# Filler matmuls that keep the tensor engine busy while the first group's score maxima run alone

A Trainium2 kernel in raw Bass, reviewed for correctness before it was run.

## The reference

~~~python
import numpy as np
import jax
import jax.numpy as jnp
def _softmax(x, axis=-1):
    return jax.nn.softmax(x, axis=axis)
def _gelu(x):
    return jax.nn.gelu(x, approximate=True)
def _silu(x):
    return jax.nn.silu(x)
def _sigmoid(x):
    return jax.nn.sigmoid(x)
def _layernorm(x, axis=-1, eps=1e-05):
    m = jnp.mean(x, axis=axis, keepdims=True)
    v = jnp.var(x, axis=axis, keepdims=True)
    return (x - m) / jnp.sqrt(v + eps)
def _scatter_add(tgt, idx, src, axis=0):
    return tgt.at[idx].add(src)
def _segment_sum(src, seg, n):
    return jax.ops.segment_sum(src, seg, n)
kernel_name = 'mk_decoder_postln_d1_seqx_r8_f3f241'
def setup_inputs(seed: int=0):
    np.random.seed(seed)
    _w = jnp.asarray
    def _rec_inputs():
        import jax
        import jax.numpy as jnp
        _rk = jax.random.key(seed)
        x = 0.0001212 + 1 * jax.random.normal(jax.random.fold_in(_rk, 1), (4, 256, 256), jnp.float32)
        _lenS = 256 - jax.random.randint(jax.random.fold_in(_rk, 7), (4,), 0, max(1, 256 // 4) + 1, jnp.int32)
        _lenS2 = 256 - jax.random.randint(jax.random.fold_in(_rk, 8), (4,), 0, max(1, 256 // 4) + 1, jnp.int32)
        _ctx_2048P = jax.random.normal(jax.random.fold_in(_rk, 11), (4, 16, 256), jnp.float32)
        _ctx_2048c = jax.random.dirichlet(jax.random.fold_in(_rk, 511), 0.3 * jnp.ones((16,), jnp.float32), (4, 256))
        _ctx_2048t = jnp.einsum('bsk,bkd->bsd', _ctx_2048c, _ctx_2048P)
        _ctx_2048t = _ctx_2048t * jax.lax.rsqrt(jnp.mean(jnp.square(_ctx_2048t)) + 1e-12) * 0.953939
        ctx_2048 = 0.000173663 + 1.0001 * (_ctx_2048t + 0.3 * jax.random.normal(jax.random.fold_in(_rk, 611), (4, 256, 256), jnp.float32))
        return (x, ctx_2048)
    x, ctx_2048 = _rec_inputs()
    def _L0_attn_setup():
        import jax, jax.numpy as jnp
        import numpy as np
        D_MODEL = 256
        N_HEADS = 32
        N_KV_HEADS = 8
        D_K = D_MODEL // N_HEADS
        REPS = N_HEADS // N_KV_HEADS
        B, S = (2, 256)
        key = jax.random.key(seed)
        ks = jax.random.split(key, 6)
        sd = 1.0 / np.sqrt(D_MODEL)
        return {'x': jax.random.normal(ks[0], (B, S, D_MODEL), jnp.float32), 'Wq': jax.random.normal(ks[1], (D_MODEL, N_HEADS * D_K), jnp.float32) * sd, 'bq': jnp.zeros((N_HEADS * D_K,), jnp.float32), 'Wk': jax.random.normal(ks[2], (D_MODEL, N_KV_HEADS * D_K), jnp.float32) * sd, 'bk': jnp.zeros((N_KV_HEADS * D_K,), jnp.float32), 'Wv': jax.random.normal(ks[3], (D_MODEL, N_KV_HEADS * D_K), jnp.float32) * sd, 'bv': jnp.zeros((N_KV_HEADS * D_K,), jnp.float32), 'Wo': jax.random.normal(ks[4], (N_HEADS * D_K, D_MODEL), jnp.float32) * sd, 'bo': jnp.zeros((D_MODEL,), jnp.float32)}
    _L0_attn_all = _L0_attn_setup()
    _L0_attn_in = {k: v for k, v in _L0_attn_all.items() if k in ('Wq', 'bq', 'Wk', 'bk', 'Wv', 'bv', 'Wo', 'bo')}
    del _L0_attn_all
    def _L0_xattn_setup():
        import jax, jax.numpy as jnp
        import numpy as np
        B_DIM, T_DIM, C_DIM = (16, 128, 256)
        def _wkv(w, u, k, v):
            Bn, Tn, Cn = k.shape
            NEG_INF = jnp.float32(-1e+38)
            def step(carry, kv_t):
                p, q, o = carry
                kt, vt = kv_t
                no = jnp.maximum(o, u + kt)
                A = jnp.exp(o - no)
                E = jnp.exp(u + kt - no)
                y = (A * p + E * vt) / (A * q + E)
                no2 = jnp.maximum(w + o, kt)
                A2 = jnp.exp(w + o - no2)
                E2 = jnp.exp(kt - no2)
                return ((A2 * p + E2 * vt, A2 * q + E2, no2), y)
            init = (jnp.zeros((Bn, Cn), k.dtype), jnp.zeros((Bn, Cn), k.dtype), jnp.full((Bn, Cn), NEG_INF, k.dtype))
            kT = jnp.moveaxis(k, 1, 0)
            vT = jnp.moveaxis(v, 1, 0)
            _, yT = jax.lax.scan(step, init, (kT, vT))
            return jnp.moveaxis(yT, 0, 1)
        key = jax.random.key(seed)
        k1, k2, k3, k4 = jax.random.split(key, 4)
        w = -jnp.exp(jax.random.normal(k1, (C_DIM,), jnp.float32))
        u = jax.random.normal(k2, (C_DIM,), jnp.float32)
        k = jax.random.normal(k3, (B_DIM, T_DIM, C_DIM), jnp.float32)
        v = jax.random.normal(k4, (B_DIM, T_DIM, C_DIM), jnp.float32)
        return {'B': B_DIM, 'T': T_DIM, 'C': C_DIM, 'w': w, 'u': u, 'k': k, 'v': v}
    _L0_xattn_all = _L0_xattn_setup()
    _L0_xattn_in = {k: v for k, v in _L0_xattn_all.items() if k in ('w', 'u')}
    del _L0_xattn_all
    def _L0_ffn_setup():
        import jax, jax.numpy as jnp
        import numpy as np
        HID = 256
        INTER = 1024
        NEXP = 8
        TOPK = 2
        EPS = 1e-05
        def _mock_fused_moe(x, selected_experts, routing_weights, expert_weight):
            y = jnp.einsum('bsh,hd->bsd', x, expert_weight)
            scale = routing_weights.sum(axis=-1, keepdims=True)
            return y * scale
        key = jax.random.key(seed)
        ks = jax.random.split(key, 6)
        s = lambda fan_in: 1.0 / np.sqrt(fan_in)
        return {'hidden_states': jax.random.normal(ks[0], (4, 512, HID), dtype=jnp.float32), 'gate_w': jax.random.uniform(ks[1], (HID, NEXP), jnp.float32, -s(HID), s(HID)), 'up_w': jax.random.uniform(ks[2], (HID, INTER), jnp.float32, -s(HID), s(HID)), 'down_w': jax.random.uniform(ks[3], (INTER, HID), jnp.float32, -s(INTER), s(INTER)), 'expert_weight': jax.random.normal(ks[4], (HID, HID), dtype=jnp.float32), 'ln_gamma': jnp.ones((HID,), jnp.float32), 'ln_beta': jnp.zeros((HID,), jnp.float32)}
    _L0_ffn_all = _L0_ffn_setup()
    _L0_ffn_in = {k: v for k, v in _L0_ffn_all.items() if k in ('gate_w', 'up_w', 'down_w', 'expert_weight', 'ln_gamma', 'ln_beta')}
    del _L0_ffn_all
    return {'x': x, 'ctx_2048': ctx_2048, 'L0_attn_Wq': _L0_attn_in['Wq'], 'L0_attn_bq': _L0_attn_in['bq'], 'L0_attn_Wk': _L0_attn_in['Wk'], 'L0_attn_bk': _L0_attn_in['bk'], 'L0_attn_Wv': _L0_attn_in['Wv'], 'L0_attn_bv': _L0_attn_in['bv'], 'L0_attn_Wo': _L0_attn_in['Wo'], 'L0_attn_bo': _L0_attn_in['bo'], 'L0_xattn_w': _L0_xattn_in['w'], 'L0_xattn_u': _L0_xattn_in['u'], 'L0_ffn_gate_w': _L0_ffn_in['gate_w'], 'L0_ffn_up_w': _L0_ffn_in['up_w'], 'L0_ffn_down_w': _L0_ffn_in['down_w'], 'L0_ffn_expert_weight': _L0_ffn_in['expert_weight'], 'L0_ffn_ln_gamma': _L0_ffn_in['ln_gamma'], 'L0_ffn_ln_beta': _L0_ffn_in['ln_beta']}
def reference(x, ctx_2048, L0_attn_Wq, L0_attn_bq, L0_attn_Wk, L0_attn_bk, L0_attn_Wv, L0_attn_bv, L0_attn_Wo, L0_attn_bo, L0_xattn_w, L0_xattn_u, L0_ffn_gate_w, L0_ffn_up_w, L0_ffn_down_w, L0_ffn_expert_weight, L0_ffn_ln_gamma, L0_ffn_ln_beta):
    import jax
    import jax.numpy as jnp
    def _L0_attn_ref(x, Wq, bq, Wk, bk, Wv, bv, Wo, bo):
        import jax, jax.numpy as jnp
        import numpy as np
        D_MODEL = 256
        N_HEADS = 32
        N_KV_HEADS = 8
        D_K = D_MODEL // N_HEADS
        REPS = N_HEADS // N_KV_HEADS
        B, S = (2, 256)
        b, s, _ = x.shape
        Q = (x @ Wq + bq).reshape(b, s, N_HEADS, D_K).transpose(0, 2, 1, 3)
        K = (x @ Wk + bk).reshape(b, s, N_KV_HEADS, D_K).transpose(0, 2, 1, 3)
        V = (x @ Wv + bv).reshape(b, s, N_KV_HEADS, D_K).transpose(0, 2, 1, 3)
        K = jnp.repeat(K, REPS, axis=1)
        V = jnp.repeat(V, REPS, axis=1)
        scores = jnp.einsum('bhqd,bhkd->bhqk', Q, K) / jnp.sqrt(jnp.float32(D_K))
        attn = jax.nn.softmax(scores, axis=-1)
        out = jnp.einsum('bhqk,bhkd->bhqd', attn, V)
        out = out.transpose(0, 2, 1, 3).reshape(b, s, N_HEADS * D_K)
        return out @ Wo + bo
    def _L0_xattn_ref(B, T, C, w, u, k, v):
        import jax, jax.numpy as jnp
        import numpy as np
        B_DIM, T_DIM, C_DIM = (16, 128, 256)
        def _wkv(w, u, k, v):
            Bn, Tn, Cn = k.shape
            NEG_INF = jnp.float32(-1e+38)
            def step(carry, kv_t):
                p, q, o = carry
                kt, vt = kv_t
                no = jnp.maximum(o, u + kt)
                A = jnp.exp(o - no)
                E = jnp.exp(u + kt - no)
                y = (A * p + E * vt) / (A * q + E)
                no2 = jnp.maximum(w + o, kt)
                A2 = jnp.exp(w + o - no2)
                E2 = jnp.exp(kt - no2)
                return ((A2 * p + E2 * vt, A2 * q + E2, no2), y)
            init = (jnp.zeros((Bn, Cn), k.dtype), jnp.zeros((Bn, Cn), k.dtype), jnp.full((Bn, Cn), NEG_INF, k.dtype))
            kT = jnp.moveaxis(k, 1, 0)
            vT = jnp.moveaxis(v, 1, 0)
            _, yT = jax.lax.scan(step, init, (kT, vT))
            return jnp.moveaxis(yT, 0, 1)
        return _wkv(w, u, k, v)
    def _L0_ffn_ref(hidden_states, gate_w, up_w, down_w, expert_weight, ln_gamma, ln_beta):
        import jax, jax.numpy as jnp
        import numpy as np
        HID = 256
        INTER = 1024
        NEXP = 8
        TOPK = 2
        EPS = 1e-05
        def _mock_fused_moe(x, selected_experts, routing_weights, expert_weight):
            y = jnp.einsum('bsh,hd->bsd', x, expert_weight)
            scale = routing_weights.sum(axis=-1, keepdims=True)
            return y * scale
        residuals = hidden_states
        logits = jnp.einsum('bsh,he->bse', hidden_states, gate_w)
        routing_weights, selected_experts = jax.lax.top_k(logits, TOPK)
        h = jnp.einsum('bsh,hi->bsi', residuals, up_w)
        h = jnp.square(jax.nn.relu(h))
        shared_out = jnp.einsum('bsi,ih->bsh', h, down_w)
        moe_out = _mock_fused_moe(hidden_states, selected_experts, routing_weights, expert_weight)
        y = shared_out + moe_out
        mu = y.mean(axis=-1, keepdims=True)
        var = jnp.mean(jnp.square(y - mu), axis=-1, keepdims=True)
        return (y - mu) * jax.lax.rsqrt(var + EPS) * ln_gamma + ln_beta
    x = _layernorm(x + _L0_attn_ref(x, L0_attn_Wq, L0_attn_bq, L0_attn_Wk, L0_attn_bk, L0_attn_Wv, L0_attn_bv, L0_attn_Wo, L0_attn_bo), axis=-1)
    x = _layernorm(x + _L0_xattn_ref(4, 256, 256, L0_xattn_w, L0_xattn_u, x, ctx_2048), axis=-1)
    x = _layernorm(x + _L0_ffn_ref(x, L0_ffn_gate_w, L0_ffn_up_w, L0_ffn_down_w, L0_ffn_expert_weight, L0_ffn_ln_gamma, L0_ffn_ln_beta), axis=-1)
    return x
_drawn_inputs = setup_inputs
def setup_inputs(seed=0):
    import zlib
    import numpy as np
    out = dict(_drawn_inputs(seed))
    spreads = {'L0_attn_bq': (0.0, 0.679),
     'L0_attn_bk': (0.0, 0.8),
     'L0_attn_bv': (0.0, 0.1),
     'L0_attn_bo': (0.0, 0.1),
     'L0_ffn_ln_gamma': (1.0, 0.2),
     'L0_ffn_ln_beta': (0.0, 0.1)}
    factors = {}
    for name, (base, spread) in spreads.items():
        noise = np.random.default_rng([zlib.crc32(name.encode()), seed]).standard_normal(out[name].shape)
        drawn = base * np.exp(spread * noise) if base else spread * noise
        out[name] = jnp.asarray(drawn.astype(out[name].dtype))
    for name, factor in factors.items():
        out[name] = (out[name] * factor).astype(out[name].dtype)
    return out
~~~

## The kernel before

This version passed the check below.

Parts that the change does not touch are left out, as marked.

~~~python
import concourse.bass as bass
from concourse import mybir
from contextlib import ExitStack
import numpy as np
def decoder_layer(nc, x, x_cols, ctx_cols, w_qk, w_post, up_w, down_w, out):
    fp32, bf16 = mybir.dt.float32, mybir.dt.bfloat16
    ALU = mybir.AluOpType
    ACT = mybir.ActivationFunctionType
    AX = mybir.AxisListType.X
    B, T, D = out.shape
    P = 128
    TT = T // P
    CT = D // P
    HD = 8
    KVD = 64
    NG = KVD // HD
    REP = D // KVD
    GS = 4
    NSET = NG // GS
    HS = GS * REP
    PARTS = 3
    HT = 2
    HALF = P // HT
    HH = HS // HT
    JH = GS // HT
    BLOCKS = [(0, 0), (0, 1), (1, 0), (0, 2), (1, 1), (2, 0)]
    SCALE = float(np.float32(1.0) / np.sqrt(np.float32(HD)))
    NI = 8
    NE = 8
    EPS = 1e-5
    NEG = -1e38
    ONE_PAIR = 1.0 + 2.0 ** -9 - 2.0 ** -16
    UNITS = 16
    PERIOD = TT * UNITS
    GROUPS = TT * B
    CHUNKS = [(b, (h,)) for b in range(B) for h in range(TT)]
    NC = len(CHUNKS)
    WIDE = sum(b < B - 1 for b, tiles in CHUNKS)
    PAIRING = 15
    AT = {
# ... lines 41 to 140 left out
        "re0": (360, 535, 677, 747, 898, 1046, 1147, 1235),
        "re2": (368, 558, 672, 748, 873, 1047, 1155, 1247),
        "re3": (377, 543, 700, 763, 864, 1048, 1154, 1248),
        "re1": (400, 540, 683, 740, 865, 1050, 1141, 1231),
        "ex0": (404, 546, 693, 772, 903, 1065, 1163, 1236),
        "den0": (405, 564, 704, 798, 919, 1085, 1165, 1245),
        "den1": (406, 570, 705, 799, 920, 1089, 1166, 1246),
        "nv0": (407, 574, 694, 796, 928, 1084, 1164, 1244),
        "ex1": (417, 559, 707, 807, 932, 1074, 1169, 1249),
        "yd0": (418, 580, 714, 808, 933, 1090, 1172, 1254),
        "num0": (421, 601, 749, 811, 931, 1114, 1170, 1251),
        "yd1": (426, 581, 728, 849, 975, 1097, 1179, 1262),
        "nv1": (431, 617, 786, 856, 1007, 1091, 1184, 1250),
        "num1": (435, 606, 750, 812, 953, 1115, 1171, 1255),
        "yn0": (436, 618, 780, 826, 954, 1117, 1185, 1257),
        "ln": (442, 602, 729, 850, 976, 1098, 1180, 1266),
        "rx": (443, 603, 730, 853, 1014, 1105, 1191, 1267),
        "unit": (453, 621, 731, 862, 1015, 1119, 1194, 1275),
        "yn1": (454, 634, 787, 857, 1008, 1118, 1186, 1259),
        "raw": (455, 635, 788, 870, 1016, 1143, 1192, 1274),
        "y": (480, 636, 789, 872, 1030, 1144, 1195, 1276),
        "yt": (483, 645, 790, 875, 1036, 1152, 1207, 1285),
        "h2": (485, 646, 804, 888, 1053, 1153, 1208, 1286),
        "st1": (486, 647, 805, 889, 1054, 1160, 1209, 1287),
        "var1": (501, 655, 806, 890, 1055, 1161, 1210, 1288),
        "pow1": (502, 658, 815, 891, 1082, 1167, 1223, 1289),
        "nor1": (511, 669, 828, 900, 1083, 1168, 1224, 1290),
        "x2": (512, 676, 833, 917, 1103, 1175, 1229, 1298),
        "x2_e": (515, 684, 843, 918, 1104, 1176, 1230, 1300),
        "expert0": (527, -1, 1019, -1, 1125, -1, 1292, -1),
        "tp0": (552, -1, 1020, -1, 1126, -1, 1310, -1),
        "eo0": (553, -1, 1028, -1, 1132, -1, 1311, -1),
        "x2b": (554, 670, 1148, 1196, 1232, 1233, 1234, 1297),
        "up0": (572, 723, 897, 934, 1156, 1182, 1268, 1306),
        "up1": (573, 738, 914, 949, 1157, 1199, 1269, 1307),
        "re_0": (579, 744, 916, 950, 1158, 1201, 1270, 1317),
        "sq0": (585, 779, 939, 951, 1187, 1212, 1271, 1321),
        "up2": (591, 761, 846, 965, 1173, 1222, 1242, 1308),
        "up3": (592, 771, 859, 966, 1177, 1238, 1243, 1319),
        "re_1": (612, 791, 869, 985, 1178, 1241, 1261, 1325),
        "sq1": (644, 817, 940, 1094, 1211, 1260, 1294, 1326),
        "down0_0": (648, -1, 1037, -1, 1206, -1, 1293, -1),
        "down0_1": (673, -1, 1038, -1, 1213, -1, 1295, -1),
        "down0_2": (674, -1, 1063, -1, 1214, -1, 1296, -1),
        "down0_3": (675, -1, 1064, -1, 1215, -1, 1299, -1),
        "h3": (687, 845, 1077, 1120, 1221, 1284, 1312, 1340),
        "expert1": (-1, 688, -1, 992, -1, 1252, -1, 1301),
        "st2": (689, 866, 1086, 1123, 1263, 1291, 1313, 1341),
        "tp1": (-1, 709, -1, 993, -1, 1253, -1, 1323),
        "eo1": (-1, 721, -1, 1018, -1, 1256, -1, 1324),
        "down1_0": (-1, 792, -1, 1078, -1, 1272, -1, 1322),
        "down1_1": (-1, 822, -1, 1092, -1, 1279, -1, 1328),
        "down1_2": (-1, 823, -1, 1109, -1, 1280, -1, 1329),
        "down1_3": (-1, 835, -1, 1110, -1, 1281, -1, 1336),
        "var2": (868, 899, 1087, 1124, 1264, 1309, 1314, 1342),
        "pow2": (896, 952, 1088, 1133, 1265, 1315, 1320, 1343),
        "nor2": (912, 973, 1093, 1197, 1277, 1316, -1, -1),
        "h4": (927, 1056, 1151, 1198, 1278, 1318, 1333, 1345),
        "st3": (977, 1057, 1188, 1237, 1302, 1330, 1334, 1346),
        "var3": (984, 1058, 1189, 1239, 1303, 1331, 1335, 1347),
        "pow3": (1039, 1059, 1190, 1240, 1304, 1332, 1338, 1348),
        "nor3": (1040, 1066, 1219, 1282, 1305, 1337, 1339, 1350),
        "store": (1049, 1258, 1273, 1283, 1327, 1344, 1349, 1351),
    }
    WARM = 8
    TICKS = range(max(max(v) for v in AT.values()) + 1)
    SQ_POOL = ()
    LOAD_AFTER = (0, 0, 0, 0, 0, 12, 24, 0, 0, 40, 0, 0, 0, 0)
    PARCELS = ((0,), (1,))
    NP = len(PARCELS)
    SCORE_MAX, SCORE_EXP, MAX_OF, EXP_OF = ({tick: n for n, tick in enumerate(AT[name])}
                                            for name in ("score_max", "score_exp", "max", "exp"))
    def before(p, batches=1):
        return max([q + 1 for q in range(p) if CHUNKS[q][0] <= CHUNKS[p][0] - batches
                    and set(CHUNKS[q][1]) & set(CHUNKS[p][1])], default=0)
    def chunk_of(b, tile):
        return next(p for p, (batch, tiles) in enumerate(CHUNKS) if batch == b and tile in tiles)
    def columns_of(p):
        tiles = CHUNKS[p][1]
        return slice(tiles[0] * P, (tiles[-1] + 1) * P)
    def width(p):
        return P * len(CHUNKS[p][1])
    def up_count(p):
        return NI * width(p) // (2 * T)
    DOWN_PARTS = 4
    ectx = ExitStack()
    with ectx:
        def sb(name, shape, dt=fp32):
            return ectx.enter_context(nc.sbuf_tensor(name, shape, dt))
        def ps(name, shape, dt=fp32):
            return ectx.enter_context(nc.psum_tensor(name, shape, dt))
        def sem(name):
            return ectx.enter_context(nc.semaphore(name))
        def flat(ap):
            return ap.rearrange("p a b -> p (a b)")
        qk_sb = sb("qk_sb", [P, w_qk.shape[1]])
        post_sb = sb("post_sb", [P, w_post.shape[1]])
        up_sb = sb("up_sb", [P, CT, NI * P])
        down_sb = sb("down_sb", [P, NI, D])
        def columns(packed, at, n):
            return packed[:, at:at + n]
        KV_COLS = CT * 2 * KVD + NSET + 1
        wkv_cols = columns(qk_sb, 0, CT * 2 * KVD).rearrange("p (c n) -> p c n", c=CT)
        wq_cols = columns(qk_sb, KV_COLS, CT * D).rearrange("p (c n) -> p c n", c=CT)
        bq_sb = columns(qk_sb, CT * 2 * KVD, NSET)
        bkv_sb = columns(qk_sb, CT * 2 * KVD + NSET, 1)
        wo_sb = columns(post_sb, 0, CT * D).rearrange("p (c n) -> p c n", c=CT)
        expert_sb = columns(post_sb, CT * D, CT * (D + NE)).rearrange("p (c n) -> p c n", c=CT)
        VECS = CT * (2 * D + NE)
        bo_sb = columns(post_sb, VECS, D)
        gamma_sb = columns(post_sb, VECS + D, D)
        beta_sb = columns(post_sb, VECS + 2 * D, D)
        decay_sb = columns(post_sb, VECS + 3 * D, CT)
        bonus_sb = columns(post_sb, VECS + 3 * D + CT, CT)
        ident = sb("ident", [P, P])
        ident_bf = sb("ident_bf", [P, P], bf16)
        minus_half = sb("minus_half", [P, TT])
        x_in = [sb(f"x_in{b}", [P, TT, D]) for b in range(B)]
        x_t = [sb(f"x_t{b}", [P, CT, T]) for b in range(B)]
        ctx_t = [sb(f"ctx_t{b}", [P, CT, T]) for b in range(B)]
        q_parts = [sb(f"q_parts{i}", [P, PARTS, NSET, T], bf16) for i in range(2)]
        k_parts = [sb(f"k_parts{i}", [KVD, PARTS, T], bf16) for i in range(2)]
        kv_rest = [sb(f"kv_rest{i}", [2 * KVD, T]) for i in range(2)]
        k_rest, v_t = [kv[0:KVD] for kv in kv_rest], [kv[KVD:2 * KVD] for kv in kv_rest]
        q_rows = [sb(f"q_rows{b}", [P, NSET, HH, T], bf16) for b in range(B)]
        k_rows = [sb(f"k_rows{b}", [P, NSET * JH, T], bf16) for b in range(B)]
        sel_q = flat(up_sb[:, :, :]).bitcast(bf16)[:, 0:PARTS * P * HD].rearrange("p (a x i r) -> p a x i r", a=PARTS, x=HH, r=HD)
        sel_k = flat(down_sb[:, :, :]).bitcast(bf16)[0:KVD, 0:PARTS * KVD * HD] \
            .rearrange("p (a x i r) -> p a x i r", a=PARTS, x=NSET * JH, r=HD)
        one_row = sb("one_row", [P, 1])
        v_cols = [sb(f"v_cols{b}", [P, TT * NSET, GS * 32 + HS]) for b in range(B)]
# ... lines 272 to 275 left out
        max_t = sb("max_t", [P, NSET, P], bf16)
        probs = [sb(f"probs{i}", [P, REP * P]) for i in range(8)]
        heads_t = [sb(f"heads_t{i}", [P, REP * P]) for i in range(2)]
        inv_sum = sb("inv_sum", [P, NSET, REP * GS])
        att = sb("att", [P, TT, CT, P])
        att_t = sb("att_t", [P, CT, T])
# ... lines 282 to 314 left out
        ps_max = [ps(f"ps_max{i}", [P, 2, T]) for i in range(2)]
        ps_exp = [ps(f"ps_exp{i}", [P, REP * P]) for i in range(2)]
        ps_heads = [ps(f"ps_heads{i}", [P, REP * P]) for i in range(2)]
        ps_a = ps("ps_a", [P, 2 * T])
        ps_b = ps("ps_b", [P, 2 * T])
# ... lines 320 to 344 left out
        s_sel_zero, s_sel_q, s_sel_k, s_one_row = sem("s_sel_zero"), sem("s_sel_q"), sem("s_sel_k"), sem("s_one_row")
        s_ksel, s_krow0, s_qsel, s_qrow0 = sem("s_ksel"), sem("s_krow0"), sem("s_qsel"), sem("s_qrow0")
        s_krows = [sem(f"s_krows{b}") for b in range(B)]
        s_max_mm = sem("s_max_mm")
# ... lines 349 to 389 left out
        A_BY = in_order([(name, b) for name in ("k", "q0", "q1", "v") for b in range(B)
# ... lines 391 to 393 left out
        A_USE = {use: i for i, use in enumerate(A_BY)}
        def a_done(engine, use):
            engine.wait_ge(s_a_read, A_USE[use] + 1)
        def a_filled(engine, use):
            engine.wait_ge(s_a, A_USE[use] + 1)
        def maxima_of(i):
            tile = 1 - (i - PAIRING) % 4 // JH
            k = sum(1 - (m - PAIRING) % 4 // JH == tile for m in range(i))
            return k // 4, JH * tile + k // 2 % 2, k % 2
        def first_step(use):
            name, p = use
            return (f"up{2 * int(name[1])}" if name[0] == "u" else f"{name}_0" if name[0] == "d" else name), p
        ffn_banks = [ps_b[:, :], flat(ps_max[0][:, :, :]), flat(ps_max[1][:, :, :]), ps_exp[0][:, :], ps_exp[1][:, :],
                     ps_heads[0][:, :]]
        def ffn_bank(name, p):
# ... lines 409 to 413 left out
        FFN_USES = [(name, p) for p in range(NC)
                    for name in [f"expert{i}" for i in CHUNKS[p][1]] + [f"u{u}" for u in range(up_count(p))]
                    + [f"down{i}" for i in CHUNKS[p][1]]]
        FFN_USE = {}
# ... lines 418 to 442 left out
        def units_up_to(s, sets):
            return UNITS * s + max(i for i in range(UNITS) if maxima_of(i)[0] in sets) + 1
        def of_sets(tile, sets):
            return tile[:, sets[0]:sets[-1] + 1]
        def row_block(rows, r):
            return rows[r::HD]
        def q_row_copies(engine, b, g, qp, among=range(PARTS)):
            for r, block in enumerate(BLOCKS):
                if block[0] == qp and block[1] in among:
                    engine.dma_start(row_block(q_rows[b][:, g], r), q_parts[b % 2][:, qp, g, :]) \
                        .then_inc(s_rows[b][g], 16)
        def k_row_copies(engine, b, kp):
            for r, block in enumerate(BLOCKS):
                if block[1] == kp:
                    engine.dma_start(row_block(k_rows[b][:, :, :], r), k_parts[b % 2][:, kp, :]) \
                        .then_inc(s_krows[b], 16)
        def rows_of_part(side, part):
# ... lines 460 to 471 left out
        SEL_COPIES = sum(len([r for r in runs(rows_of_part(0, part)) if r]) for part in range(PARTS))
        k_banks = [ps_b, ps_exp[1]]
        q_banks = [ps_exp[0], ps_heads[0], ps_b, ps_exp[1]]
        def q_bank(b, g):
            return ps_heads[g][:, 0:T] if b == 0 else ps_a[:, 0:T]
        block = ectx.enter_context(nc.Block())
        @block.sync
        def _(sp):
# ... lines 480 to 493 left out
            for tick in TICKS:
# ... lines 495 to 512 left out
                for s in range(GROUPS):
                    b, h = s // TT, s % TT
                    for n, sets in enumerate(PARCELS):
                        if AT[f"mc{n}"][s] == tick:
                            a_done(sp, (f"m{n}", s))
                            for g in sets:
                                sp.dma_start(row_block(q_rows[b][:, g, :, h * P:h * P + P], len(BLOCKS)),
                                             max_t[:, g, :]).then_inc(s_mrows[s % 3][g], 16)
                for p, (b, tiles) in enumerate(CHUNKS):
# ... lines 522 to 528 left out
            for i in range(TT):
                sp.wait_ge(s_store[i], 16 * stores(NC, i))
        @block.tensor
        def _(pe):
            def open_a(use):
                if A_USE[use] >= 1:
                    a_done(pe, A_BY[A_USE[use] - 1])
            def open_ffn(name, p):
                k, n = ffn_bank(name, p), FFN_USE[name, p]
                if n >= 1:
                    pe.wait_ge(s_ffn_read[k], n)
                elif k in (1, 2):
                    pe.wait_ge(s_max, UNITS * GROUPS)
                elif k in (3, 4):
                    pe.wait_ge(s_exp, UNITS * GROUPS)
                elif k == 5:
                    pe.wait_ge(s_att, GROUPS - 1)
            def transposes(src, p):
                n = width(p)
                for c in range(CT):
                    for k, i in enumerate(CHUNKS[p][1]):
                        last = nc.tensor.transpose(ps_a[:, c * n + k * P:c * n + k * P + P],
                                                   src[:, i, c * P:c * P + P], ident[:, :])
                last.then_inc(s_a, 1)
            def maxima_unit(s, i):
                n, b, h = UNITS * s + i, s // TT, s % TT
                g, j, half = maxima_of(i)
                at, jj = HALF * (j // JH), j % JH
                if b == 0:
                    if h == 0 and i % 8 == 0:
                        pe.wait_ge(s_krow0, g + 1)
                    if h == 0 and g == 0:
                        pe.wait_ge(s_qrow0, 2 * jj + half + 1)
                elif h == 0 and i == 0:
                    pe.wait_ge(s_krows[b], 16 * len(BLOCKS))
                if h == 0 and i % 8 == 0 and (b >= 1 or g >= 1):
                    pe.wait_ge(s_rows[b][g], 16 * len(BLOCKS))
                if n >= 2:
                    pe.wait_ge(s_max, n - 1)
                for r in range(2):
                    last = nc.tensor.matmul(ps_max[n % 2][:, r, :],
                                            q_rows[b][at:at + HALF, g, REP * jj + 2 * half + r, h * P:h * P + P],
                                            k_rows[b][at:at + HALF, JH * g + jj, :], start=True, stop=True)
                last.then_inc(s_max_mm, 1)
            def exp_unit(s, i):
                n, b, h = UNITS * s + i, s // TT, s % TT
                g, kt, j = i // 8, (i // 4) % 2, i % 4
                at, jj = HALF * (j // JH), j % JH
                if i % 8 == 0:
                    pe.wait_ge(s_mrows[s % 3][g], 16 * (s // 3 + 1))
                if n >= 2:
                    pe.wait_ge(s_exp, n - 1)
                nc.tensor.matmul(ps_exp[n % 2][:, :], k_rows[b][at:at + HALF, JH * g + jj, kt * P:kt * P + P],
                                 q_rows[b][at:at + HALF, g, REP * jj:REP * jj + REP, h * P:h * P + P],
                                 start=True, stop=True).then_inc(s_exp_mm, 1)
            def pv_group(s, i):
                n, b = 4 * s + i, s // TT
                g, kt = i // 2, i % 2
                if s % TT == 0 and i == 0:
                    a_done(pe, ("v", b))
                pe.wait_ge(s_exp, 4 * n + 4)
                if i == 0 and s < 2:
                    pe.wait_ge(s_qrest[s], 1)
                if i == 0 and s >= 2:
                    pe.wait_ge(s_att, s - 1)
                for j in range(GS):
                    at = (NSET * kt + g) * (GS * 32 + HS) + 32 * j - HS * g
                    last = nc.tensor.matmul(ps_heads[s % 2][32 * j:32 * j + 32, :], flat(v_cols[b][:, :, :])[:, at:at + 32],
                                            probs[(4 * n + j) % 8][:, :], start=(i == 0), stop=(i == 2 * NSET - 1))
                last.then_inc(s_pv, 1)
            def idle_matmul(src):
                nc.tensor.matmul(ps_exp[0][:, :], src[:, 0:P], src[:, 0:P].rearrange("p (a t) -> p a t", a=1)
                                 .broadcast_to([P, REP, P]), start=True, stop=True)
            pe.wait_ge(s_warm, 1)
            for i in range(WARM):
                idle_matmul(flat(max_t[:, :, :]))
            pe.wait_ge(s_ident, 2)
            for tick in TICKS:
                n = SCORE_EXP.get(tick)
                if n is not None:
                    exp_unit(n // UNITS, n % UNITS)
                n = SCORE_MAX.get(tick)
                if n is not None:
                    maxima_unit(n // UNITS, n % UNITS)
                for kp, done in enumerate((s_k1, s_k2, s_k3)):
                    if AT["ksel"][kp] == tick:
                        pe.wait_ge(done, 1)
                        if kp == 0:
                            pe.wait_ge(s_sel_k, SEL_COPIES)
                        for x in range(NSET * JH):
                            ins = nc.tensor.matmul(k_banks[x // 2][:, x % 2 * T:x % 2 * T + T],
                                                   sel_k[:, kp, x].rearrange("p i r -> p (i r)"), k_parts[0][:, kp, :],
                                                   start=(kp == 0 and x % 2 == 0),
                                                   stop=(kp == PARTS - 1 and x % 2 == 1))
                            if kp == PARTS - 1 and x % 2 == 1:
                                ins.then_inc(s_ksel, 1)
                for x, bank in enumerate(q_banks):
                    for qp, done in enumerate((s_q1, s_q2, s_q3)):
                        if AT[f"qsel{x}"][qp] == tick:
                            pe.wait_ge(done[0], 1)
                            if x == 0 and qp == 0:
                                pe.wait_ge(s_sel_q, SEL_COPIES)
                            if x == 1 and qp == 0:
                                pe.wait_ge(s_qrest[0], 1)
                            if x >= 2 and qp == 0:
                                pe.wait_ge(s_krow0, x - 1)
                            for y in range(2):
                                ins = nc.tensor.matmul(bank[:, y * T:y * T + T], sel_q[:, qp, 2 * x + y].rearrange("p i r -> p (i r)"),
                                                       q_parts[0][:, qp, 0, :],
                                                       start=(qp == 0 and y == 0), stop=(qp == PARTS - 1 and y == 1))
                            if qp == PARTS - 1:
                                ins.then_inc(s_qsel, 1)
                if tick in AT.get("idle", ()):
                    idle_matmul(ident_bf)
                for b in range(B):
                    if AT["k"][b] == tick:
                        if b == 0:
                            pe.wait_ge(s_wkv, 16)
                        open_a(("k", b))
                        pe.wait_ge(s_xt[b], 16)
                        for c in range(CT):
                            last = nc.tensor.matmul(ps_a[:, 0:T], wkv_cols[:, c, :], x_t[b][:, c, :],
                                                    start=(c == 0), stop=(c == CT - 1))
                        last.then_inc(s_a, 1)
                    for g in range(NSET):
                        if AT[f"q{g}"][b] == tick:
                            if b == 0:
                                pe.wait_ge(s_wq, 16)
                            else:
                                open_a((f"q{g}", b))
                            pe.wait_ge(s_xt[b], 16)
                            for c in range(CT):
                                last = nc.tensor.matmul(q_bank(b, g), wq_cols[:, c, g * P:g * P + P],
                                                        x_t[b][:, c, :], start=(c == 0), stop=(c == CT - 1))
                            last.then_inc(s_q0 if b == 0 else s_a, 1)
                    if AT["v"][b] == tick:
                        open_a(("v", b))
                        a_done(pe, ("k", b))
                        for i in range(TT):
                            last = nc.tensor.transpose(ps_a[:, i * KVD:i * KVD + KVD], v_t[b % 2][:, i * P:i * P + P],
                                                       ident[KVD:P, KVD:P])
                        last.then_inc(s_a, 1)
                for s in range(GROUPS):
                    for n, sets in enumerate(PARCELS):
                        if AT[f"m{n}"][s] == tick:
                            open_a((f"m{n}", s))
                            pe.wait_ge(s_mparts[n], s + 1)
                            for g in sets:
                                last = nc.tensor.transpose(ps_a_bf[:, g * P:g * P + P],
                                                           maxima_hi[s % 2][:, g].rearrange("p u a h -> p (u a h)"),
                                                           ident_bf[:, :])
                            last.then_inc(s_a, 1)
                    for i in range(2 * NSET):
                        if AT[f"pv{i}"][s] == tick:
                            pv_group(s, i)
                    if AT["ht"][s] == tick:
                        pe.wait_ge(s_heads, s + 1)
                        for r in range(REP):
                            last = nc.tensor.transpose(ps_heads[s % 2][:, r * P:r * P + P],
                                                       heads_t[s % 2][:, r * P:r * P + P], ident[:, :])
                        last.then_inc(s_headst, 1)
                for p, (b, tiles) in enumerate(CHUNKS):
                    n = width(p)
                    if AT["att"][p] == tick:
                        open_a(("att", p))
                        pe.wait_ge(s_att, TT * b + tiles[-1] + 1)
                        for c in range(CT):
                            for k, i in enumerate(tiles):
                                last = nc.tensor.transpose(ps_a[:, c * n + k * P:c * n + k * P + P], att[:, i, c, :],
                                                           ident[:, :])
                        last.then_inc(s_a, 1)
                    if AT["op"][p] == tick:
                        if p == 0:
                            pe.wait_ge(s_w_post, 16)
                        open_a(("op", p))
                        a_done(pe, ("att", p))
                        for k, i in enumerate(tiles):
                            for c in range(CT):
                                last = nc.tensor.matmul(ps_a[:, k * D:k * D + D], att_t[:, c, i * P:i * P + P],
                                                        wo_sb[:, c, :], start=(c == 0), stop=(c == CT - 1))
                        last.then_inc(s_a, 1)
# ... lines 710 to 713 left out
                    if AT["yt"][p] == tick:
                        open_a(("yt", p))
                        pe.wait_ge(s_y, p + 1)
                        for k, i in enumerate(tiles):
                            for c in range(CT):
                                last = nc.tensor.transpose(ps_a[:, k * D + c * P:k * D + c * P + P],
                                                           y_t[:, c, i * P:i * P + P], ident[:, :])
                        last.then_inc(s_a, 1)
# ... lines 722 to 725 left out
                    for i in tiles:
                        if AT[f"expert{i}"][p] == tick:
# ... lines 728 to 730 left out
                            for c in range(CT):
                                last = nc.tensor.matmul(ffn_banks[k][:, 0:D + NE], x2_t[:, c, i * P:i * P + P],
                                                        expert_sb[:, c, :], start=(c == 0), stop=(c == CT - 1))
                            last.then_inc(s_ffn[k], 1)
                    per_bank = NI // up_count(p)
                    for u in range(up_count(p)):
                        for half in range(2):
# ... lines 738 to 745 left out
                            for v in range(half * per_bank // 2, (half + 1) * per_bank // 2):
                                m = per_bank * u + v
                                for c in range(CT):
                                    last = nc.tensor.matmul(ffn_banks[k][:, v * n:v * n + n],
                                                            up_sb[:, c, m * P:m * P + P], x2_t[:, c, columns_of(p)],
                                                            start=(c == 0), stop=(c == CT - 1))
                            if half == 1:
                                last.then_inc(s_ffn[k], 1)
                    for i in tiles:
                        for part in range(DOWN_PARTS):
# ... lines 756 to 762 left out
                            for m in range(part * ms, (part + 1) * ms):
                                if i == tiles[0] and m % per_bank == 0:
                                    pe.wait_ge(s_inner, ups_before(p) + m // per_bank + 1)
                                last = nc.tensor.matmul(down_part(p, i), inner_t[:, m, i * P:i * P + P],
                                                        down_sb[:, m, :], start=(m == 0), stop=(m == NI - 1))
                            if part == DOWN_PARTS - 1:
                                last.then_inc(s_ffn[ffn_bank(f"down{i}", p)], 1)
        @block.scalar
        def _(act):
# ... lines 772 to 788 left out
            for tick in TICKS:
                n = EXP_OF.get(tick)
                if n is not None:
                    act.wait_ge(s_exp_mm, n + 1)
                    if n >= 8:
                        act.wait_ge(s_pv, (n - 8) // 4 + 1)
                    nc.scalar.activation(probs[n % 8][:, :], ps_exp[n % 2][:, :], ACT.Exp,
                                         scale=SCALE).then_inc(s_exp, 1)
                for x in range(2):
                    if AT["kev"][x] == tick:
                        act.wait_ge(s_ksel, x + 1)
                        act.wait_ge(s_one_row, 1)
                        nc.scalar.activation(flat(k_rows[0][:, 2 * x:2 * x + 2, :]), k_banks[x][:, :],
                                             ACT.Identity, bias=one_row[:, 0:1]).then_inc(s_krow0, 1)
                for x in range(4):
                    if AT["qev"][x] == tick:
                        act.wait_ge(s_qsel, x + 1)
                        nc.scalar.activation(flat(q_rows[0][:, 0, 2 * x:2 * x + 2, :]), q_banks[x][:, :],
                                             ACT.Copy).then_inc(s_qrow0, 1)
                for b in range(B):
                    if AT["kv"][b] == tick:
# ... lines 810 to 836 left out
                for s in range(GROUPS):
                    for n, sets in enumerate(PARCELS):
                        if s >= 1 and AT[f"mt{n}"][s] == tick:
                            a_filled(act, (f"m{n}", s))
                            at = slice(sets[0] * P, (sets[-1] + 1) * P)
                            for g in sets:
                                act.wait_ge(s_mrows[(s - 1) % 3][g], 16 * ((s - 1) // 3 + 1))
                            nc.scalar.activation(flat(max_t[:, :, :])[:, at], ps_a_bf[:, at],
                                                 ACT.Copy).then_inc(s_a_read, 1)
                    if AT["he"][s] == tick:
# ... lines 847 to 944 left out
        def _(gp):
# ... lines 946 to 953 left out
            gp.wait_ge(s_ident, 1)
            gp.tensor_copy(ident_bf[:], ident[:]).then_inc(s_ident, 1)
            for i in range(2):
                gp.memset(maxima[i][:, :, :, PARTS:HD], 0.0).then_inc(s_zeros, 1)
# ... lines 958 to 965 left out
            for tick in TICKS:
                for b in range(1, B):
                    if AT["clear_k"][b] == tick:
                        gp.memset(flat(k_rows[b][:, :, :]).bitcast(fp32), ONE_PAIR).then_inc(s_ones, 1)
                    if AT["clear_q"][b] == tick:
                        gp.memset(q_rows[b][:].rearrange("p g h t -> p (g h t)").bitcast(fp32), 0.0).then_inc(s_ones, 1)
                    if AT["clear_v"][b] == tick:
                        own(gp.memset(v_cols[b][:], 0.0))
# ... lines 974 to 1111 left out
        def _(dve):
# ... lines 1113 to 1146 left out
            settle()
            selector(nc.vector.tensor_copy, sel_k, 1, KVD, NSET * JH, s_sel_k)
            nc.vector.tensor_reduce(one_row[:, :], ident[:, :].rearrange("p (i r) -> p r i", r=HD)[:, len(BLOCKS):len(BLOCKS) + 1, :],
                                    AX, ALU.max).then_inc(s_one_row, 1)
            nc.vector.memset(q_rows[0][:, 1], 0.0).then_inc(s_q0_zero, 1)
            for tick in TICKS:
                n = MAX_OF.get(tick)
                if n is not None:
                    s, i = n // UNITS, n % UNITS
                    g, j, half = maxima_of(i)
                    dve.wait_ge(s_max_mm, n + 1)
                    if i == 0 and s >= 2:
                        for k in range(NP):
                            a_filled(dve, (f"m{k}", s - 2))
                    at = REP * (j % JH) + 2 * half
                    nc.vector.tensor_reduce(maxima[s % 2][:, g, j // JH, 0, at:at + 2], ps_max[n % 2][:, :, :], AX,
                                            ALU.max, negate=True).then_inc(s_max, 1)
                if AT["kr"][0] == tick:
                    dve.wait_ge(s_wkv, 16)
# ... lines 1166 to 1193 left out
                for s in range(GROUPS):
                    for n, sets in enumerate(PARCELS):
# ... lines 1196 to 1206 left out
                        if s == 0 and AT[f"mt{n}"][s] == tick:
                            a_filled(dve, (f"m{n}", s))
                            at = slice(sets[0] * P, (sets[-1] + 1) * P)
                            nc.vector.tensor_copy(flat(max_t[:, :, :])[:, at], ps_a_bf[:, at]).then_inc(s_a_read, 1)
                    if AT["hn"][s] == tick:
                        b, h = s // TT, s % TT
# ... lines 1213 to 1220 left out
                        nc.vector.tensor_tensor(
                            att[:, h, :, :].rearrange("p g (x d) -> p g x d", d=HD), view[:, :, :, 0:HD],
                            inv_sum[:, :, :].rearrange("p g (x d) -> p g x d", d=1)
                            .broadcast_to([P, NSET, REP * GS, HD]), ALU.mult).then_inc(s_att, 1)
                for p, (b, tiles) in enumerate(CHUNKS):
                    cols, n = columns_of(p), width(p)
# ... lines 1227 to 1311 left out
                    if AT["y"][p] == tick:
# ... lines 1313 to 1316 left out
                        nc.vector.scalar_tensor_tensor(y_t[:, :, cols], y_den[:, :, cols], 2.0, y_num[:, :, cols],
                                                       ALU.subtract, ALU.mult, reverse0=True).then_inc(s_y, 1)
                    if AT["h2"][p] == tick:
                        a_filled(dve, ("yt", p))
# ... lines 1321 to 1375 left out
INPUTS = ["x", "x_cols", "ctx_cols", "w_qk", "w_post", "up_w", "down_w"]
# ... lines 1377 to 1406 left out
def kernel(**inputs):
# ... lines 1408 to 1413 left out
    for name in INPUTS:
        a = np.ascontiguousarray(laid[name])
        arrays[f"in_{name}"] = a
        args.append(nc.dram_tensor(f"in_{name}", a.shape, mybir.dt.from_np(a.dtype), kind="ExternalInput").ap())
    args.append(nc.dram_tensor("out_y", shape, mybir.dt.float32, kind="ExternalOutput").ap())
# ... lines 1419 to 1422 left out
~~~

## The change

While the first group's score maxima run there are no exponent matmuls yet, so TensorE works in short bursts between VectorE reductions and its clock can fall back. The change issues one extra matmul after each of maxima units 3 to 13. It has the shape and operands of an exponent unit and writes into `ps_exp[0]`, which the first real exponent unit later overwrites with `start=True`. The older hook for idle matmuls in the tick loop is removed.

~~~diff
--- before.py
+++ after.py
@@ -202,8 +202,9 @@
         "nor3": (1040, 1066, 1219, 1282, 1305, 1337, 1339, 1350),
         "store": (1049, 1258, 1273, 1283, 1327, 1344, 1349, 1351),
     }
     WARM = 8
+    RAMP = range(3, 14)
     TICKS = range(max(max(v) for v in AT.values()) + 1)
     SQ_POOL = ()
     LOAD_AFTER = (0, 0, 0, 0, 0, 12, 24, 0, 0, 40, 0, 0, 0, 0)
     PARCELS = ((0,), (1,))
@@ -595,8 +596,15 @@
                     at = (NSET * kt + g) * (GS * 32 + HS) + 32 * j - HS * g
                     last = nc.tensor.matmul(ps_heads[s % 2][32 * j:32 * j + 32, :], flat(v_cols[b][:, :, :])[:, at:at + 32],
                                             probs[(4 * n + j) % 8][:, :], start=(i == 0), stop=(i == 2 * NSET - 1))
                 last.then_inc(s_pv, 1)
+            def keep_busy(i):
+                j = maxima_of(i)[1]
+                at = HALF * (j // JH)
+                pe.wait_ge(s_krow0, 1)
+                pe.wait_ge(s_qrow0, 2)
+                nc.tensor.matmul(ps_exp[0][:, :], k_rows[0][at:at + HALF, 0, 0:P],
+                                 q_rows[0][at:at + HALF, 0, 0:REP, 0:P], start=True, stop=True)
             def idle_matmul(src):
                 nc.tensor.matmul(ps_exp[0][:, :], src[:, 0:P], src[:, 0:P].rearrange("p (a t) -> p a t", a=1)
                                  .broadcast_to([P, REP, P]), start=True, stop=True)
             pe.wait_ge(s_warm, 1)
@@ -609,8 +617,10 @@
                     exp_unit(n // UNITS, n % UNITS)
                 n = SCORE_MAX.get(tick)
                 if n is not None:
                     maxima_unit(n // UNITS, n % UNITS)
+                    if n in RAMP:
+                        keep_busy(n % UNITS)
                 for kp, done in enumerate((s_k1, s_k2, s_k3)):
                     if AT["ksel"][kp] == tick:
                         pe.wait_ge(done, 1)
                         if kp == 0:
@@ -637,10 +647,8 @@
                                                        q_parts[0][:, qp, 0, :],
                                                        start=(qp == 0 and y == 0), stop=(qp == PARTS - 1 and y == 1))
                             if qp == PARTS - 1:
                                 ins.then_inc(s_qsel, 1)
-                if tick in AT.get("idle", ()):
-                    idle_matmul(ident_bf)
                 for b in range(B):
                     if AT["k"][b] == tick:
                         if b == 0:
                             pe.wait_ge(s_wkv, 16)
~~~

## The check

The check is the build for the chip, then a run in the instruction-level simulator with its race detector on. The run must end, and the outputs must be finite and agree with the reference within bounds. The ways it can end:

A. it passes
B. a data race: two accesses to the same memory (SBUF, PSUM or DRAM) that nothing orders, a PSUM bank conflict among them
C. a semaphore race: a wait that different increments can meet, or an increment or clear that is not ordered with a wait and can change what the wait sees
D. deadlock or hang: instructions wait on each other for ever, whether the build finds the cycle, the simulator stops, or the run times out
E. NaN or inf turns up in an output or on the way
F. wrong values: finite, but they differ from the reference by more than the check allows
G. a read of memory that was never written or still holds another tile's data, or an access out of bounds
H. the build refuses the kernel: no space, an operand or instruction that the hardware rules do not allow, or a check of the builder such as low-precision accumulation
I. the chip stops the program with an error

## The review, before the run

**What is new.** For n in 3..13, all in group s=0 (b=0, h=0), `keep_busy` writes `ps_exp[0]`. It reads `k_rows[0][at:at+HALF, 0, 0:P]` and `q_rows[0][at:at+HALF, 0, 0:REP, 0:P]`. It increments nothing, so every existing semaphore count is unchanged.

**Waits.** Unit 2 has j=0, half=1, so `maxima_unit` has already waited for `s_qrow0` ≥ 2. Unit 0 waited for `s_krow0` ≥ 1. The two new waits are therefore met when reached, and no deadlock or new semaphore race follows.

**Initialised operands.** `kev[0]` fills `k_rows[0]` blocks 0 and 1 on all 128 partitions. `qev[0]` and `qev[1]` fill `q_rows[0][:, 0, 0:4]`. Both are covered by the waits.

**Shapes.** A 64-row stationary operand of 128 columns, a moving operand of 4×128 and one 512-column fp32 bank match `exp_unit`. The build should accept this.

**`ps_exp[0]`.**
- It was q-selection bank 0, and its ScalarE read is covered by `s_qrow0` ≥ 2.
- The next owner is exponent unit 0, on the same queue and with `start=True`.
- `PAIRING = 15` gives maxima unit i the opposite row tile to exponent unit i−15. That suggests exponent unit 0 comes near maxima unit 15, after the last filler.
- Successive fillers change row tile (units 4 and 5 use tiles 1 and 0) while sharing one bank. The PSUM page of the Trainium skill forbids concurrent writes to one bank from different row tiles. Two maxima matmuls and a wait on `s_max` lie between fillers, so this is a lesser worry.

**`k_rows[0]`.** Batch 0 gets its ones row from the `kev` bias. No later write was found in the lines shown.

**`q_rows[0]`, set 0: the place that deserves the least trust.** Sync later writes the maxima into the same tensor: `sp.dma_start(row_block(q_rows[b][:, g, :, h * P:h * P + P], len(BLOCKS)), max_t[:, g, :])`. For s=0, g=0 this covers partitions 6, 14, …, 126, all eight head slots and columns 0..127. The filler reads 64 contiguous partitions, slots 0..3 and those same columns. The overlap is exact on eight partitions per filler.

Before the change this was ordered. `maxima_of` puts set 0 in units 0..7. Those reads precede the reductions, `s_mparts[0]`, the `m0` transposes, `mt0` and then the copy. Real exponent units read the rows only after `s_mrows[s % 3][g]`.

Fillers 8..13 still read set 0 after its units are over. A filler is ordered before the copy only if it precedes `m0` of group 0 in PE program order. Nothing orders it after the copy, because `keep_busy` never waits on `s_mrows`.

The tick table for `m0` is left out, so its place must be estimated:
- A maxima reduction reads 512 fp32 from PSUM, about (120+512)/0.96 ≈ 660 ns.
- PE can issue unit 9 once reduction 7 is done.
- Splitting the maxima, the transpose and the `mt0` copy take perhaps 1 to 2 µs, and the DMA's fixed cost is about 2 µs.
- That is about six units, so exponent unit 0 lands near unit 15, in agreement with `PAIRING`.
- Counting back, `m0` falls near units 10 to 12 and the copy is in flight near units 11 to 15.

Fillers around 11 to 13 would then read rows the DMA is writing. The `s_max` waits in later maxima units may order PE after `mt0`, but not after the DMA completes. The product is discarded, so the output would stay right, but the race detector objects to the unordered read and write. It would be safe only if `m0` for group 0 came after unit 13.

**Numerics.** The filler result is never read, so wrong values or NaN in the output are unlikely.

A 0.19, B 0.75, C 0.01, D 0.01, E 0.005, F 0.01, G 0.015, H 0.01, I 0.00

Forecast: B

## The result

The version failed with a data race.

~~~text
PsumBankConflict: PSUM bank conflict (core 0): PE WRITE(ps_exp0) and the earlier PE WRITE(ps_exp0) both use PSUM bank 2, partitions 0-31, and nothing orders them: the earlier instruction is PE instruction #62 and engine PE is only synchronized with PE instructions through #56. PSUM collision: two Tensor Engine matmuls from different row tiles (stationary operands at SBUF partitions 64 and 0, tiling mode 64x128) write the same PSUM bank quadrant (partitions 0-127 and 0-127) without ordering. The PE array runs different row tiles of one tiling mode concurrently; on trn2 this is NRT error 1004 (PSUM_COLLISION) at 4 or more fp32 columns per matmul and silently wrong sums at 1-2 columns. Order the two with a semaphore wait, or put them on different banks. (neuron-cc's scheduler fences such pairs, in a pass concourse does not run; Tile serializes the accesses to each PSUM bank.)
Prior Instruction I-346 :  PE Matmult wait:S[s_qrow0]>=2 out=[dt.float32@ps_exp0_set:[[512, 128], [1, 512]]] in=[dt.bfloat16@q_rows0_set+262144:[[4096, 64], [256, 4], [1, 128]], dt.bfloat16@k_rows0_set+65536:[[1024, 64], [1, 128]]] start_tensor_calc=True stop_tensor_calc=True tile_size=(64, 128) tile_position=(64, 0) 
Current Instruction I-353 :  PE Matmult wait:S[s_qrow0]>=2 out=[dt.float32@ps_exp0_set:[[512, 128], [1, 512]]] in=[dt.bfloat16@q_rows0_set:[[4096, 64], [256, 4], [1, 128]], dt.bfloat16@k_rows0_set:[[1024, 64], [1, 128]]] start_tensor_calc=True stop_tensor_calc=True tile_size=(64, 128) tile_position=(0, 0) 
~~~

## The repair

A later version passed the same check. Against the failing version:

~~~diff
--- before.py
+++ after.py
@@ -591,41 +591,39 @@
                 if i == 0 and s < 2:
                     pe.wait_ge(s_qrest[s], 1)
                 if i == 0 and s >= 2:
                     pe.wait_ge(s_att, s - 1)
                 for j in range(GS):
                     at = (NSET * kt + g) * (GS * 32 + HS) + 32 * j - HS * g
                     last = nc.tensor.matmul(ps_heads[s % 2][32 * j:32 * j + 32, :], flat(v_cols[b][:, :, :])[:, at:at + 32],
                                             probs[(4 * n + j) % 8][:, :], start=(i == 0), stop=(i == 2 * NSET - 1))
                 last.then_inc(s_pv, 1)
-            def keep_busy(i):
-                j = maxima_of(i)[1]
-                at = HALF * (j // JH)
+            def keep_busy():
                 pe.wait_ge(s_krow0, 1)
                 pe.wait_ge(s_qrow0, 2)
-                nc.tensor.matmul(ps_exp[0][:, :], k_rows[0][at:at + HALF, 0, 0:P],
-                                 q_rows[0][at:at + HALF, 0, 0:REP, 0:P], start=True, stop=True)
+                nc.tensor.matmul(ps_exp[0][:, :], k_rows[0][0:HALF, 0, 0:P], q_rows[0][0:HALF, 0, 0:REP, P:2 * P],
+                                 start=True, stop=True)
             def idle_matmul(src):
                 nc.tensor.matmul(ps_exp[0][:, :], src[:, 0:P], src[:, 0:P].rearrange("p (a t) -> p a t", a=1)
                                  .broadcast_to([P, REP, P]), start=True, stop=True)
             pe.wait_ge(s_warm, 1)
             for i in range(WARM):
                 idle_matmul(flat(max_t[:, :, :]))
             pe.wait_ge(s_ident, 2)
             for tick in TICKS:
                 n = SCORE_EXP.get(tick)
                 if n is not None:
                     exp_unit(n // UNITS, n % UNITS)
                 n = SCORE_MAX.get(tick)
                 if n is not None:
                     maxima_unit(n // UNITS, n % UNITS)
                     if n in RAMP:
-                        keep_busy(n % UNITS)
+                        keep_busy()
                 for kp, done in enumerate((s_k1, s_k2, s_k3)):
                     if AT["ksel"][kp] == tick:
                         pe.wait_ge(done, 1)
                         if kp == 0:
                             pe.wait_ge(s_sel_k, SEL_COPIES)
                         for x in range(NSET * JH):
                             ins = nc.tensor.matmul(k_banks[x // 2][:, x % 2 * T:x % 2 * T + T],
                                                    sel_k[:, kp, x].rearrange("p i r -> p (i r)"), k_parts[0][:, kp, :],
                                                    start=(kp == 0 and x % 2 == 0),
~~~

## Why

**The lines.** `keep_busy` picks its row tile with `at = HALF * (j // JH)`, where j comes from the maxima unit it follows. It always writes the same bank, through `nc.tensor.matmul(ps_exp[0][:, :], ...)`, and increments no semaphore.

**Row tiles, counted out.** With `PAIRING = 15`, `maxima_of` gives tile `1 - (i - 15) % 4 // 2`. The fillers therefore start at these partitions:
- 3 and 4 at 64
- 5 and 6 at 0
- 7 and 8 at 64
- 9 and 10 at 0
- 11 and 12 at 64
- 13 at 0

The tool's pair has the same form: the earlier matmul has `tile_position=(64, 0)`, the later one `(0, 0)`, and both write 512 columns of `ps_exp0`. The first such change is from filler 4 to filler 5. The instruction numbers are not tied to trips here.

**Why nothing orders them.** Between fillers 4 and 5 the wait that follows PE's own recent progress is in the maxima unit: `pe.wait_ge(s_max, n - 1)`. Take filler 5:
- Unit 5 waits for `s_max` ≥ 4, so reductions 0 to 3 are done.
- Reduction 3 waited for `s_max_mm` ≥ 4, so the matmuls of unit 3 are done.
- Fillers 3 and 4 come after unit 3 on the queue, so this evidence does not cover them.

In general, the wait on `s_max` tells filler n PE's progress through unit n−2, and fillers n−2 and n−1 lie beyond that. This fits `only synchronized with PE instructions through #56` when the earlier write is `#62`. The filler's own waits, `s_krow0` ≥ 1 and `s_qrow0` ≥ 2, concern ScalarE's evacuations of selections issued before filler 3 and say nothing about earlier fillers. Unit 5's `s_qrow0` ≥ 3 was already waited for in unit 4, before filler 4. Program order does not count for this pair, because different row tiles of one tiling mode run concurrently.

The real exponent units also alternate row tiles. They alternate banks by `n % 2` and wait with `pe.wait_ge(s_exp, n - 1)`, so the previous user of the bank has been read. The fillers have neither protection.

**The repair.** Fixing both operands at `0:HALF` removes the reported conflict, because every filler now uses row tile 0. Exponent unit 0, the next user of `ps_exp[0]`, has j=0 and also starts at partition 0. The conflicting pairing no longer exists, so this is a cure and does more than silence the check.

The move from `0:P` to `P:2 * P` does not touch this fault. It takes the filler off the query columns that sync's copy of `max_t` writes for group 0. Group 1's copy into the new columns follows group 1's own maxima, later in PE order than unit 13. The new columns are initialised, because `qev` fills whole rows.

Removing the `idle` hook has no part in the fault. `RAMP` sets which units get a filler, and its range spans five changes of row tile. Dropping the argument of `keep_busy` only follows from the fixed tile.

**Not settled.** The run stopped at its first finding, so it does not show whether the `q_rows[0]` read also raced with the copy. That depends on the ticks of `m0`, which are left out. No run separates the two edits: fixing the row tile alone is not run.

## On a chip

By the Trainium skill's PSUM page, two TensorE writes from different row tiles into one bank and quadrant at once raise a bank collision, and the run completes with status 1004, at 4 or more fp32 columns per matmul; these matmuls write 512. Whether two fillers would really overlap in time is not shown, since two maxima matmuls and a wait lie between them. The filler's product is never used, so the harm to expect from this pair is the error status, not wrong outputs.

## The review in hindsight

The letter was right, but the main cause named was not the one reported. The review had the true fault in hand. It computed "units 4 and 5 use tiles 1 and 0", saw that they share one bank, and cited the rule. It then set this aside: "Two maxima matmuls and a wait on `s_max` lie between fillers, so this is a lesser worry."

That step did not count whether the wait covers the previous filler. `pe.wait_ge(s_max, n - 1)` at n=5 proves reductions 0 to 3 done, hence unit 3's matmuls. Filler 4 is issued after unit 4, so it is not covered. The intervening matmuls write `ps_max` and order nothing on `ps_exp[0]`. One line of counting would have turned the lesser worry into the forecast's main ground.

The forecast rested instead on the `q_rows[0]` read against the DMA of the maxima. The overlap of partitions, slots and columns was worked out correctly, and the repair moves the read off those columns. No run above shows that race, and its timing was an estimate over left-out ticks.

## What to carry to other kernels

When a matmul is added that reuses one PSUM bank and quadrant, list the row tile and the tiling mode of each successive write to that bank and quadrant; if the tile changes within one tiling mode, find a wait or an explicit drain that proves the earlier writes from the other tile complete, or keep to one row tile or use different banks. Count what that wait really proves: a wait that lags two units behind says nothing about a filler issued after the newer unit. Other matmuls of the same tiling mode in between, or program order on TensorE, do not order different row tiles of that mode. A scratch write that nobody reads must keep the bank rules too.
